# Transformer layer with gated attention, linear recurrence, routed experts and MLP

A Trainium2 kernel in raw Bass, and a series of changes to it. Each change is traced through the code, then its result is given.

Each engine runs `schedule`, which calls `body(b, q)` for b from -2 to B; one body works on batch b and also on early stages of batches b + 1 and b + 2, with the middle batches in a two-batch `Fori` loop. PE writes matmuls and transposes into the eight PSUM banks of `ps`, ACT and DVE read them out, and Pool does masking, inverse roots and some elementwise work in SBUF. The expert loop steps through E = 8 experts: PE's `up(e)` fills banks 0 to 2 or 3 to 5, ACT writes `lin` and `ga`, DVE forms `gc` and `act_t`, and `down(e)` accumulates into bank 7. All ordering between engines comes from semaphores: an instruction raises a `Signal` with `then_inc`, and a consumer waits for the value that `done(signal, batch, count)` computes.

## The inputs

The reference program's inputs, by name, type and shape:

~~~text
L0_attn_x: float32 [16, 512, 128]
L0_attn_ln1_g: float32 [128]
L0_attn_ln1_b: float32 [128]
L0_attn_WQ: float32 [128, 128]
L0_attn_bQ: float32 [128]
L0_attn_WK: float32 [128, 128]
L0_attn_bK: float32 [128]
L0_attn_WV: float32 [128, 128]
L0_attn_bV: float32 [128]
L0_attn_WO: float32 [128, 128]
L0_attn_bO: float32 [128]
L0_attn_Wg: float32 [128, 128]
L0_attn_bg: float32 [128]
L0_attn_A: float32 [64]
L0_attn_Bw: float32 [128, 64]
L0_attn_Cw: float32 [64, 128]
L0_attn_ln2_g: float32 [128]
L0_attn_ln2_b: float32 [128]
L0_attn_W1: float32 [128, 512]
L0_attn_b1: float32 [512]
L0_attn_W2: float32 [512, 128]
L0_attn_b2: float32 [128]
L0_ffn_norm_weight: float32 [128]
L0_ffn_gate_weight: bfloat16 [8, 128]
L0_ffn_gate_bias: bfloat16 [8]
L0_ffn_mlp1_weight: bfloat16 [8, 256, 128]
L0_ffn_mlp1_bias: bfloat16 [8, 256]
L0_ffn_mlp2_weight: bfloat16 [8, 128, 128]
L0_ffn_mlp2_bias: bfloat16 [8, 128]
~~~

## The kernel

This version passes the check below. Parts that the changes do not touch are left out, as marked.

~~~python
from contextlib import ExitStack
import numpy as np
import concourse.bass as bass
from concourse import mybir
ALU = mybir.AluOpType
ACT = mybir.ActivationFunctionType
AX = mybir.AxisListType
F32 = mybir.dt.float32
BF16 = mybir.dt.bfloat16
B, T, D = 16, 512, 128
P = 128
NT = T // P
H, DH = 16, 8
NPAIR = H // 2
HG = 4
NG = H // HG
NCH = NG * NT
N = 64
DFF = 512
NJ = DFF // P
E, I = 8, 128
VW = 32
NPART = 3
SHIFT = 6 * DH
EPS = 1e-5
LIMIT, ALPHA = 7.0, 1.702
G_LIMIT = float(LIMIT / (1.0 + np.exp(-ALPHA * LIMIT)))
SCALE = float(1.0 / np.sqrt(np.float32(DH)))
NEG = -1e30
TIE = -1e-37
CONSTS = 4
class Signal:
    def __init__(self, sem, per):
        self.sem, self.per = sem, per
def build(nc, a, out):
    with ExitStack() as ctx:
        def sb(name, shape, dt=F32):
            return ctx.enter_context(nc.sbuf_tensor(name, shape, dt))
        def signal(name, per):
            return Signal(ctx.enter_context(nc.semaphore(name)), per)
        ps = ctx.enter_context(nc.psum_tensor("ps", [P, 8, 512], F32))
        def bank(k):
            return ps[:, k, :]
        def bank_t(k):
            return ps[:, k, :].rearrange("p (t d) -> p t d", t=NT)
        def bank_bf2(k):
            return ps[:, k, :].bitcast(BF16)[:, T:]
        def bank_bf(k):
            return ps[:, k, :].bitcast(BF16)[:, 0:T]
# ... lines 50 to 101 left out
        NPT = 4
# ... lines 103 to 126 left out
        s1 = sb("s1", [P, NT, D])
        x1 = sb("x1", [P, NT, D])
        x1b = sb("x1b", [P, NT, D])
        st2 = sb("st2", [P, NT, 6])
        mv2 = sb("mv2", [P, NT, 2])
        v2t = sb("v2t", [P, NT])
        r3 = sb("r3", [P, NT])
        h2 = sb("h2", [P, NT, D])
        h2T = sb("h2T", [P, T])
        hid = sb("hid", [P, NJ, T])
        sres = sb("sres", [P, NT, D])
        ga = sb("ga", [P, 2, T])
        warm = sb("warm", [P, NT])
        lin = sb("lin", [P, 2, T])
        gc = sb("gc", [P, 2, T])
        act_t = sb("act_t", [P, 3, T])
        cb = sb("cb", [P, NT, D], BF16)
        z = sb("z", [P, NT, D], BF16)
        zth = sb("zth", [P, NT, D])
        ob = sb("ob", [P, NT, D])
        blank_set = signal("blank_set", 1)
        pool_set = signal("pool_set", 1)
        weights_in = signal("weights_in", 1)
        pad_in = signal("pad_in", 1)
        expert_ps = signal("expert_ps", 1)
# ... lines 152 to 241 left out
        def apart(eng, b):
            if not isinstance(b, int):
                eng.sem_inc(spare[eng], 1)
        def set_spare(eng, name):
            spare[eng] = ctx.enter_context(nc.semaphore(name))
        def done(signal, batch, count=None):
            value = batch * signal.per + (signal.per if count is None else count)
            if isinstance(value, int) and value <= 0:
                return consts.sem, CONSTS
            return signal.sem, value
        x_d = a["x"].rearrange("b (t p) d -> b p t d", p=P)
        o_d = out.rearrange("b (t p) d -> b p t d", p=P)
        def row_of(v):
            return v.rearrange("(o d) -> o d", o=1).broadcast_to([P, v.shape[0]])
        def col_of(v, n=1):
            return v.rearrange("(j p) -> p j", j=n)
        WEIGHTS = [
# ... lines 259 to 269 left out
        PADDED = [
# ... lines 271 to 274 left out
        BLANKS = [
# ... lines 276 to 279 left out
        ONES = [
# ... lines 281 to 283 left out
        qk_d = nc.dram_tensor("qk_parts", (2, P, 6, T), BF16, kind="Internal").ap()
        nm_d = nc.dram_tensor("minus_maxima", (NPART * H, T), BF16, kind="Internal").ap()
        def at(tensor, b):
            return tensor[b] if isinstance(b, int) else tensor[bass.ds(b, 1)].rearrange("o p t d -> (o p) t d")
        block = ctx.enter_context(nc.Block())
        def schedule(eng, body):
            for b in range(-2, 2):
                body(b, b % 2)
            with eng.Fori(1, B // 2 - 1) as pair:
                body(2 * pair, 0)
                body(2 * pair + 1, 1)
            for b in range(B - 2, B + 1):
                body(b, b % 2)
        def has(b, lo=0):
            return not isinstance(b, int) or lo <= b < B
        def all_set(eng):
            for s, n in ((blank_set, len(BLANKS) + len(ONES)), (pool_set, 9), (weights_in, 16 * len(WEIGHTS)),
                         (pad_in, 16 * len(PADDED)), (expert_sb, 6), (consts, CONSTS)):
                eng.wait_ge(s.sem, n)
# ... lines 303 to 356 left out
        def _(pe):
# ... lines 358 to 421 left out
            def turn_out(b, g):
                pe.wait_ge(*done(ot_ok, b, g + 1))
                if g == 0:
                    pe.wait_ge(*done(cb_ok, b - 1))
                else:
                    pe.wait_ge(*done(ao_ok, b, g))
                for t in range(NT):
                    mm = nc.tensor.transpose(bank_t(7)[:, t], ot[:, P * t:P * (t + 1)], ident[:])
                mm.then_inc(ott_ps.sem, 1)
            def turn4(k, src):
                for t in range(NT):
                    mm = nc.tensor.transpose(k[:, P * t:P * (t + 1)], src(t), identb[:] if src(t).dtype == BF16 else ident[:])
                return mm
            def body(b, q):
                main, nxt, nx2 = has(b), has(b + 1), has(b + 2)
                for n in range(NCH + 4):
# ... lines 438 to 447 left out
                    if nx2 and n == NCH:
                        pe.wait_ge(*done(h0_ok, b + 2))
                        if main:
                            pe.wait_ge(*done(exp_ok, b, NCH))
                        else:
                            for s in (st_ok, qkr_ok, v_ok):
                                pe.wait_ge(*done(s, b + 1))
                        turn4(bank(0), lambda t: h0[:, t]).then_inc(hT_ps.sem, 1)
                    if nx2 and n == NCH + 2:
                        pe.wait_ge(*done(hT_ok, b + 2))
                        nc.tensor.matmul(bank(1), wq[:], hT[:], start=True, stop=True).then_inc(q_ps.sem, 1)
                        nc.tensor.matmul(bank(2), wk[:], hT[:], start=True, stop=True).then_inc(k_ps.sem, 1)
                if main:
                    turn_out(b, NG - 1)
                if nx2:
                    nc.tensor.matmul(bank(0), bw[:], hT[:], start=True, stop=True).then_inc(u_ps.sem, 1)
                    for t in range(NT):
                        mm = nc.tensor.matmul(bank_t(3)[:, t], hT[:, P * t:P * (t + 1)], wv[:], start=True, stop=True)
                    mm.then_inc(v_ps.sem, 1)
                if nxt:
# ... lines 468 to 472 left out
                    pe.wait_ge(*done(route, b + 1))
                    turn4(bank_bf2(5), lambda t: cp[:, t]).then_inc(cT_ps.sem, 1)
                if nx2:
                    if not main:
# ... lines 477 to 480 left out
                if main:
# ... lines 482 to 491 left out
                    pe.wait_ge(*done(ao_ok, b, NG))
                    turn4(bank(7), lambda t: ao[:, t]).then_inc(aoT_ps.sem, 1)
                def up(e):
                    k = 3 * (e % 2)
                    if e < 2 and nx2:
                        for s in ((st_ok, qkr_ok), (v_ok, gpre_ok))[e]:
                            pe.wait_ge(*done(s, b + 2))
                    if e == 1:
                        pe.wait_ge(*done(s1_ok, b))
                    elif e >= 2:
                        pe.wait_ge(*done(ga_ok, b, e - 1))
                        pe.wait_ge(*done(gc_ok, b, e - 1))
                    for s in range(2):
                        nc.tensor.matmul(bank(k + s), m1[:, e, s], nfT[:, q], start=True, stop=True)
                    nc.tensor.matmul(bank(k + 2), sel[:, e], cT[:, q], start=True, stop=True).then_inc(up_ps.sem, 1)
                def down(e):
                    pe.wait_ge(*done(act_ok, b, e + 1))
                    for t in range(NT):
                        mm = nc.tensor.matmul(bank_t(7)[:, t], act_t[:, e % 3, P * t:P * (t + 1)], m2[:, e], start=False,
                                              stop=e == E - 1, skip_group_check=True)
                    mm.then_inc(down_ps.sem, 1)
                def router():
                    turn4(bank_bf(6), lambda t: nf[:, t]).then_inc(nfT_ps.sem, 1)
                def logits():
                    pe.wait_ge(*done(nfn_ok, b + 2))
                    for t in range(NT):
                        mm = nc.tensor.matmul(bank(6)[:, T // 2 + E * t:T // 2 + E * (t + 1)], nfn[:, P * t:P * (t + 1)], gw[:], start=True, stop=True)
                    mm.then_inc(lg_ps.sem, 1)
                def mlp_up(j):
                    if j == 0:
                        pe.wait_ge(*done(h2T_ok, b))
                    elif j == 1:
                        pe.wait_ge(*done(ga_ok, b, E - 1))
                    elif j == 3:
                        pe.wait_ge(*done(gc_ok, b, E - 1))
                    nc.tensor.matmul(bank((6, 0, 1, 2)[j]), w1[:, P * j:P * (j + 1)], h2T[:], start=True, stop=True).then_inc(w1_ps.sem, 1)
                if main:
                    pe.wait_ge(*done(nfT_ok, b))
                    up(0)
                    pe.wait_ge(*done(aoT_ok, b))
                    for t in range(NT):
                        mm = nc.tensor.matmul(bank_t(6)[:, t], aoT[:, P * t:P * (t + 1)], wo[:], start=False, stop=True,
                                              skip_group_check=True)
                    mm.then_inc(wo_ps.sem, 1)
                    up(1)
                    for t in range(NT):
                        nc.tensor.matmul(bank_t(7)[:, t], cT[:, q, P * t:P * (t + 1)], b2st[:], start=t == 0,
                                         stop=False, skip_group_check=True)
                    for e in range(2, E):
                        up(e)
                        if e == 6:
                            pe.wait_ge(*done(h2_ok, b))
                            if nx2:
                                pe.wait_ge(*done(lg_ok, b + 2))
                            turn4(bank(6), lambda t: h2[:, t]).then_inc(h2T_ps.sem, 1)
                        if nx2 and e == 3:
                            pe.wait_ge(*done(nf_ok, b + 2))
                            pe.wait_ge(*done(t1_ok, b))
                            router()
                        if nx2 and e == 4:
                            logits()
                        down(e - 2)
                    mlp_up(0)
                    mlp_up(1)
                    down(E - 2)
                    mlp_up(2)
                    mlp_up(3)
                    down(E - 1)
# ... lines 560 to 573 left out
        def _(act):
# ... lines 575 to 578 left out
                nc.scalar.activation(dst, bank_bf(k), ACT.Copy).then_inc(expert_sb.sem, 1)
            all_set(act)
            def body(b, q):
                main, nxt, nx2 = has(b), has(b + 1), has(b + 2)
                if has(b - 1):
                    act.wait_ge(*done(z_ok, b - 1))
                    act.wait_ge(*done(w_ok, b - 2))
                    nc.scalar.activation(zth[:], z[:], ACT.Tanh, scale=0.5).then_inc(zth_ok.sem, 1)
                if nxt:
                    act.wait_ge(*done(gpre_ok, b + 1))
                    act.wait_ge(*done(x1_ok, b - 1))
                    nc.scalar.activation(gth[:, 1 - q], gpre[:], ACT.Tanh, scale=0.5).then_inc(gth_ok.sem, 1)
                if main:
                    nc.scalar.activation(warm[:], half[:], ACT.Exp)
                for n in range(NCH + 4):
                    if main and n < NCH:
                        act.wait_ge(*done(sT_ps, b, n + 1))
                        if n >= NPT:
                            act.wait_ge(*done(pv_ps, b, n - NPT + 1))
                        else:
                            act.wait_ge(*done(pv_ps, b - 1, NCH - NPT + n + 1))
                        w_q = 2 * P if n % NT < NT - 1 else P
                        src = ps[:, 2 * (n % 2):2 * (n % 2) + 2, :].rearrange("p c (r q) -> p (c r) q", r=2)[:, :, 0:w_q]
                        nc.scalar.activation(pt[:, n % NPT, :, 0:w_q], src, ACT.Exp, scale=SCALE).then_inc(exp_ok.sem, 1)
                    if main and n >= 6 and (n - 6) % NT == 0:
                        g = (n - 6) // NT
                        act.wait_ge(*done(pv_ps, b, NT * (g + 1)))
                        act.wait_ge(*done(ott_ps, b, g))
                        nc.scalar.activation(ot[:], bank(6), ACT.Copy).then_inc(ot_ok.sem, 1)
                    if nx2 and n == 7:
                        act.wait_ge(*done(xn_ok, b + 2))
                        act.wait_ge(*done(xc_copied, b))
                        nc.scalar.activation(xc[:, q], xn[:, q], ACT.Copy).then_inc(xc_ok.sem, 1)
                    if nx2 and 10 <= n < 10 + NT:
                        t = n - 10
                        act.wait_ge(*done(r2_step, b + 2))
                        act.wait_ge(*done(hT_ps, b + 1))
                        nc.scalar.activation(h0[:, t], xn[:, q, t], ACT.Copy, scale=r2[:, t:t + 1]).then_inc(h0_ok.sem, 1)
                    if nxt and n == 1:
                        act.wait_ge(*done(route, b + 1, 4))
                        nc.scalar.activation(ex[:], ld[:], ACT.Exp).then_inc(ex_ok.sem, 1)
                    if nx2 and n == NCH:
                        act.wait_ge(*done(hT_ps, b + 2))
                        act.wait_ge(*done(g_ps, b + 1))
                        nc.scalar.activation(hT[:], bank(0), ACT.Identity, bias=cols["ln1_b"][:], scale=cols["ln1_g"][:]).then_inc(hT_ok.sem, 1)
                    if main and n == NCH:
                        nc.scalar.activation(warm[:], half[:], ACT.Gelu_apprx_sigmoid)
                if nx2:
                    act.wait_ge(*done(stacks_in, b + 1))
                    for n, (signal_ps, dst, bias) in enumerate(((q_ps, qp, "bQ"), (k_ps, kp, "bK"))):
                        act.wait_ge(*done(signal_ps, b + 2))
                        nc.scalar.activation(dst[:, 0], bank(1 + n), ACT.Identity, bias=cols[bias][:]).then_inc(qkhi_ok.sem, 1)
                if nxt:
                    act.wait_ge(*done(nm_ps, b + 1))
                    act.wait_ge(*done(cT_ps, b + 1))
                    act.wait_ge(*done(shift_in, b))
                    nc.scalar.activation(nmT[:], bank_bf(5)[0:NPART * H, :], ACT.Copy).then_inc(nmT_ok.sem, 1)
                    act.wait_ge(*done(down_ps, b - 1))
                    nc.scalar.activation(cT[:, 1 - q], bank_bf2(5), ACT.Copy).then_inc(cT_ok.sem, 1)
                def router_in():
                    act.wait_ge(*done(nfT_ps, b + 2))
                    act.wait_ge(*done(nfT_ok, b + 1))
                    act.wait_ge(*done(lg_ps, b + 1))
                    nc.scalar.activation(nfn[:], bank_bf(6), ACT.Copy).then_inc(nfn_ok.sem, 1)
                if main:
                    act.wait_ge(*done(aoT_ps, b))
                    act.wait_ge(*done(wo_ps, b - 1))
                    nc.scalar.activation(aoT[:], bank(7), ACT.Copy).then_inc(aoT_ok.sem, 1)
                    for e in range(E):
                        act.wait_ge(*done(up_ps, b, e + 1))
                        if e >= 2:
                            act.wait_ge(*done(gc_ok, b, e - 1))
# ... lines 651 to 654 left out
                        else:
                            act.wait_ge(*done(act_ok, b - 1))
                        nc.scalar.activation(lin[:, e % 2], bank(3 * (e % 2) + 1), ACT.Identity, bias=mbias[:, e, 1:2]).then_inc(lin_ok.sem, 1)
                        nc.scalar.activation(ga[:, e % 2], bank(3 * (e % 2)), ACT.Gelu_apprx_sigmoid, bias=mbias[:, e, 0:1]).then_inc(ga_ok.sem, 1)
                        if nx2 and e == 3:
                            router_in()
                        if e == 6:
                            act.wait_ge(*done(h2T_ps, b))
                            act.wait_ge(*done(w1_ps, b - 1))
                            nc.scalar.activation(h2T[:], bank(6), ACT.Identity, bias=cols["ln2_b"][:], scale=cols["ln2_g"][:]).then_inc(h2T_ok.sem, 1)
                    for j, k in enumerate((6, 0, 1, 2)):
                        act.wait_ge(*done(w1_ps, b, j + 1))
                        if j == 0:
                            act.wait_ge(*done(w2_ps, b - 1))
                        nc.scalar.activation(hid[:, j], bank(k), ACT.Gelu, bias=b1c[:, j:j + 1]).then_inc(hid_ok.sem, 1)
                    act.wait_ge(*done(down_ps, b))
                    act.wait_ge(*done(z_ok, b - 1))
# ... lines 672 to 676 left out
        def _(dve):
# ... lines 678 to 683 left out
            dve.wait_ge(pad_in.sem, 16 * len(PADDED))
            nc.vector.tensor_scalar(ncw[0:N, :], cw[0:N, :], -1.0, None, ALU.mult).then_inc(consts.sem, 1)
            nc.vector.tensor_copy(mbias[:, :, 0:1], mb_b[:, :, 0:1]).then_inc(consts.sem, 1)
            nc.vector.tensor_scalar(mbias[:, :, 1:2], mb_b[:, :, 1:2], 1.0, None, ALU.add).then_inc(consts.sem, 1)
            nc.vector.tensor_copy(gbias[:], gbias_b[:]).then_inc(consts.sem, 1)
            all_set(dve)
            def finish(b, part):
                if part == 0:
                    dve.wait_ge(*done(zth_ok, b))
                    nc.vector.scalar_tensor_tensor(out=zth[:], in0=zth[:], scalar=1.0, in1=z[:], op0=ALU.add, op1=ALU.mult).then_inc(y_ok.sem, 1)
                else:
                    dve.wait_ge(*done(y_ok, b))
                    dve.wait_ge(*done(s_ok, b))
                    nc.vector.scalar_tensor_tensor(out=sres[:], in0=zth[:], scalar=0.5, in1=sres[:], op0=ALU.mult, op1=ALU.mult).then_inc(w_ok.sem, 1)
            def norm_stats(b, q, tiles):
                if tiles[0] == 0:
                    dve.wait_ge(*done(x_in, b))
                    dve.wait_ge(*done(mv_ok, b - 1))
                for t in tiles:
                    bn = nc.vector.bn_stats(stats[:, t], xl[:, q, t])
                bn.then_inc(stats_ok.sem, 1)
            def norm_moments(b):
                dve.wait_ge(*done(stats_ok, b))
                dve.wait_ge(*done(xn_ok, b - 1))
                apart(dve, b)
                for t in range(NT):
                    bn = nc.vector.bn_aggr(mv[:, t], stats[:, t])
                bn.then_inc(mv_ok.sem, 1)
            def norm_x(b, q, tiles):
                if tiles[0] == 0:
                    dve.wait_ge(*done(r1_step, b))
                    dve.wait_ge(*done(xn_copied, b - 2))
                for t in tiles:
                    ts = nc.vector.tensor_scalar(xn[:, q, t], xl[:, q, t], mv[:, t, 0:1], r1[:, t:t + 1], ALU.subtract, ALU.mult)
                ts.then_inc(xn_ok.sem, 1)
            def squares(b, q, tiles):
                if tiles[0] == 0:
                    dve.wait_ge(*done(xc_ok, b))
                    dve.wait_ge(*done(rs_step, b - 1))
                for t in tiles:
                    tr = nc.vector.tensor_tensor_reduce(junk[:, t], xc[:, q, t], xc[:, q, t], 1.0, 0.0, ALU.mult, ALU.add, sq[:, t:t + 1])
                tr.then_inc(sq_ok.sem, 1)
            def norm_f(b, q, tiles):
                if tiles[0] == 0:
                    dve.wait_ge(*done(rs_step, b))
                    dve.wait_ge(*done(nfT_ps, b - 1))
                for t in tiles:
                    ts = nc.vector.scalar_tensor_tensor(out=nf[:, t], in0=xc[:, q, t], scalar=rs[:, t:t + 1], in1=rows["nw"][:],
                                                        op0=ALU.mult, op1=ALU.mult)
                ts.then_inc(nf_ok.sem, 1)
            def route_rank(b):
                dve.wait_ge(*done(lg_ok, b))
                shape = [P, NT, E, E]
                nc.vector.tensor_tensor(dl[:], lg[:].unsqueeze(2).to_broadcast(shape), lg[:].unsqueeze(3).to_broadcast(shape),
                                        ALU.subtract).then_inc(route.sem, 1)
                nc.vector.tensor_reduce(lmax[:], lg[:], AX.X, ALU.max).then_inc(route.sem, 1)
                dve.wait_ge(*done(route, b, 2))
                nc.vector.tensor_tensor(bt[:], dl[:], tie[:].unsqueeze(1).to_broadcast(shape), ALU.is_gt).then_inc(route.sem, 1)
                nc.vector.tensor_tensor(ld[:], lg[:], lmax[:].unsqueeze(2).to_broadcast([P, NT, E]), ALU.subtract).then_inc(route.sem, 1)
                dve.wait_ge(*done(route, b, 4))
                nc.vector.tensor_reduce(rank[:], bt[:], AX.X, ALU.add).then_inc(route.sem, 1)
            def route_mix(b, part):
                if part == 0:
                    dve.wait_ge(*done(route, b, 5))
                    dve.wait_ge(*done(ex_ok, b))
                    nc.vector.scalar_tensor_tensor(out=exs[:], in0=rank[:], scalar=2.0, in1=ex[:], op0=ALU.is_lt, op1=ALU.mult).then_inc(route.sem, 1)
                    dve.wait_ge(*done(route, b, 6))
                    nc.vector.tensor_reduce(zs[:], exs[:], AX.X, ALU.add).then_inc(route.sem, 1)
                elif part == 1:
                    dve.wait_ge(*done(route, b, 7))
                    nc.vector.reciprocal(zr[:], zs[:]).then_inc(route.sem, 1)
                    dve.wait_ge(*done(route, b, 8))
                    nc.vector.tensor_tensor(cmb[:], exs[:], zr[:].unsqueeze(2).to_broadcast([P, NT, E]), ALU.mult).then_inc(route.sem, 1)
                elif part == 2:
                    dve.wait_ge(*done(route, b, 9))
                    dve.wait_ge(*done(cT_ps, b - 1))
                    nc.vector.tensor_copy(cp[:, :, 0:E], cmb[:]).then_inc(route.sem, 1)
                    dve.wait_ge(*done(route, b, 10))
                    nc.vector.tensor_tensor(cr[:], cmb[:], cp[:, :, 0:E], ALU.subtract).then_inc(route.sem, 1)
                else:
                    dve.wait_ge(*done(route, b, 11))
                    nc.vector.tensor_copy(cp[:, :, E:2 * E], cr[:]).then_inc(route.sem, 1)
                    dve.wait_ge(*done(route, b, 12))
                    nc.vector.tensor_tensor(cp[:, :, 2 * E:3 * E], cr[:], cp[:, :, E:2 * E], ALU.subtract).then_inc(route.sem, 1)
            def body(b, q):
                main, nxt, nx2 = has(b), has(b + 1), has(b + 2)
                def logits_in():
                    dve.wait_ge(*done(lg_ps, b + 2))
                    dve.wait_ge(*done(route, b + 1))
                    nc.vector.tensor_tensor(lg[:], bank(6)[:, T // 2:T // 2 + NT * E].rearrange("p (t e) -> p t e", e=E),
                                            gbias[:].unsqueeze(1).to_broadcast([P, NT, E]), ALU.add).then_inc(lg_ok.sem, 1)
                for n in range(NCH + 5):
# ... lines 776 to 801 left out
                    if nxt and n == NCH:
                        dve.wait_ge(*done(mx_ok, b + 1))
                        dve.wait_ge(*done(nm_ps, b))
                        nc.vector.tensor_scalar(nm[:, :, 0], mx[:], -1.0, None, ALU.mult).then_inc(nm_step.sem, 1)
                        dve.wait_ge(*done(nm_step, b + 1, 1))
                        nc.vector.scalar_tensor_tensor(out=mr[:], in0=mx[:], scalar=-1.0, in1=nm[:, :, 0], op0=ALU.mult, op1=ALU.subtract).then_inc(nm_step.sem, 1)
                        dve.wait_ge(*done(nm_step, b + 1, 2))
                        nc.vector.tensor_copy(nm[:, :, 1], mr[:]).then_inc(nm_step.sem, 1)
                        dve.wait_ge(*done(nm_step, b + 1, 3))
                        nc.vector.tensor_tensor(nm[:, :, 2], mr[:], nm[:, :, 1], ALU.subtract).then_inc(nm_step.sem, 1)
                    if main and n >= 8 and (n - 8) % NT == 0:
                        g = (n - 8) // NT
# ... lines 814 to 820 left out
                        nc.vector.tensor_tensor(ao[:, :, HG * DH * g:HG * DH * (g + 1)].rearrange("p t (h v) -> p t h v", v=DH),
                                                o[:, :, :, 0:DH], rz[:].unsqueeze(3).to_broadcast([P, NT, HG, DH]), ALU.mult).then_inc(ao_ok.sem, 1)
                if nx2:
                    for n, (hi, rest, bias) in enumerate(((qp, qr, "bQ"), (kp, kr, "bK"))):
                        dve.wait_ge(*done(qkhi_ok, b + 2, n + 1))
                        dve.wait_ge(*done(qklo_ok, b + 1, n + 1))
                        nc.vector.scalar_tensor_tensor(out=rest[:], in0=bank(1 + n), scalar=cols[bias][:], in1=hi[:, 0],
                                                       op0=ALU.add, op1=ALU.subtract).then_inc(qkr_ok.sem, 1)
                    dve.wait_ge(*done(v_ps, b + 2))
                    dve.wait_ge(*done(pv_ps, b))
                    shape = [P, NT, H, DH]
                    nc.vector.tensor_tensor(va[:, q, :, :, 0:DH], bank_t(3).rearrange("p t (h v) -> p t h v", v=DH),
                                            rows["bV"][:].rearrange("p (h v) -> p h v", v=DH).unsqueeze(1).to_broadcast(shape), ALU.add).then_inc(v_ok.sem, 1)
                    dve.wait_ge(*done(g_ps, b + 2))
                    dve.wait_ge(*done(gth_ok, b + 1))
                    nc.vector.tensor_tensor(gpre[:], bank_t(4), rows["bg"][:].unsqueeze(1).to_broadcast([P, NT, D]), ALU.add).then_inc(gpre_ok.sem, 1)
                if nx2:
                    dve.wait_ge(*done(u_ps, b + 2))
                    dve.wait_ge(*done(cw_ps, b))
                    nc.vector.tensor_tensor_scan(st[0:N, q], acol[0:N, :].to_broadcast([N, T]), bank(0)[0:N], 0.0, ALU.mult, ALU.add).then_inc(st_ok.sem, 1)
                if main:
                    dve.wait_ge(*done(cw_ps, b))
                    dve.wait_ge(*done(xn_copied, b))
                    nc.vector.tensor_tensor(s1[:], bank_t(5), xnr[:], ALU.add).then_inc(s1_ok.sem, 1)
                    def clip(e):
                        dve.wait_ge(*done(lin_ok, b, e + 1))
                        nc.vector.tensor_scalar(lin[:, e % 2], lin[:, e % 2], 1.0 - LIMIT, 1.0 + LIMIT, ALU.max, ALU.min).then_inc(clip_ok.sem, 1)
                    for e in range(E):
                        if e == 0:
                            clip(0)
                        dve.wait_ge(*done(ga_ok, b, e + 1))
                        if e >= 2:
                            dve.wait_ge(*done(act_ok, b, e - 1))
                        nc.vector.scalar_tensor_tensor(out=gc[:, e % 2], in0=ga[:, e % 2], scalar=G_LIMIT, in1=bank(3 * (e % 2) + 2),
                                                       op0=ALU.min, op1=ALU.mult).then_inc(gc_ok.sem, 1)
                        if 0 < e < E - 1:
                            clip(e + 1)
                        dve.wait_ge(*done(gc_ok, b, e + 1))
                        if e >= 3:
                            dve.wait_ge(*done(down_ps, b, e - 2))
                        else:
                            dve.wait_ge(*done(down_ps, b - 1))
                        dve.wait_ge(*done(clip_ok, b, e + 1))
                        nc.vector.tensor_tensor(act_t[:, e % 3], lin[:, e % 2], gc[:, e % 2], ALU.mult).then_inc(act_ok.sem, 1)
                        if e == 0:
                            dve.wait_ge(*done(wo_ps, b))
                            dve.wait_ge(*done(gth_ok, b))
                            dve.wait_ge(*done(x1b_ok, b - 1))
                            dve.wait_ge(*done(h2_ok, b - 1))
                            nc.vector.scalar_tensor_tensor(out=x1[:], in0=gth[:, q], scalar=1.0, in1=bank_t(6), op0=ALU.add, op1=ALU.mult).then_inc(t1_ok.sem, 1)
                            dve.wait_ge(*done(t1_ok, b))
                            dve.wait_ge(*done(s1_ok, b))
                            nc.vector.scalar_tensor_tensor(out=x1[:], in0=x1[:], scalar=0.5, in1=s1[:], op0=ALU.mult, op1=ALU.add).then_inc(x1_ok.sem, 1)
                            clip(1)
                        if e == 1:
                            dve.wait_ge(*done(x1_ok, b))
                            for t in range(NT):
                                bn = nc.vector.bn_stats(st2[:, t], x1[:, t])
                            bn.then_inc(st2_ok.sem, 1)
                            dve.wait_ge(*done(st2_ok, b))
                            apart(dve, b)
                            for t in range(NT):
                                bn = nc.vector.bn_aggr(mv2[:, t], st2[:, t])
                            bn.then_inc(mv2_ok.sem, 1)
                        if nx2 and e == 4:
                            logits_in()
                elif nx2:
                    logits_in()
                if nx2:
                    dve.wait_ge(*done(nfn_ok, b + 2))
                    nc.vector.tensor_copy(nfT[:, q], nfn[:]).then_inc(nfT_ok.sem, 1)
                    route_rank(b + 2)
                if main:
                    dve.wait_ge(*done(cb_ok, b))
                    dve.wait_ge(*done(xc_copied, b))
                    nc.vector.tensor_tensor(z[:], xcr[:], cb[:], ALU.add).then_inc(z_ok.sem, 1)
                if main:
                    dve.wait_ge(*done(w2_ps, b))
                    dve.wait_ge(*done(x1b_ok, b))
                    dve.wait_ge(*done(ob_ok, b - 1))
                    nc.vector.tensor_tensor(sres[:], bank_t(6), x1b[:], ALU.add).then_inc(s_ok.sem, 1)
            set_spare(dve, "dve_waited")
            schedule(dve, body)
        @block.gpsimd
        def _(pool):
            pool.wait_ge(blank_set.sem, len(BLANKS))
            sg = lambda i: i.then_inc(pool_set.sem, 1)
            for m in (ident, identb):
                sg(nc.gpsimd.affine_select(out=m[:], in_=m[:], compare_op=ALU.not_equal, fill=1.0, base=0, pattern=[[-1, P]], channel_multiplier=1))
            sg(nc.gpsimd.affine_select(out=mask[:, :, 0:P], in_=mask[:, :, 0:P], compare_op=ALU.is_ge, fill=NEG, base=-1, pattern=[[0, 2], [1, P]], channel_multiplier=-1))
            sg(nc.gpsimd.affine_select(out=mask[:, :, P:], in_=mask[:, :, P:], compare_op=ALU.is_ge, fill=NEG, base=0, pattern=[[0, 2], [-1, P]], channel_multiplier=1))
            sg(nc.gpsimd.affine_select(out=tie[:], in_=tie[:], compare_op=ALU.is_ge, fill=TIE, base=0, pattern=[[-1, E], [1, E]], channel_multiplier=0))
            for c in range(NPART):
                if c:
                    pool.wait_ge(pool_set.sem, 5 + c)
                sg(nc.gpsimd.affine_select(out=sel[:], in_=sel[:], compare_op=ALU.not_equal, fill=1.0, base=-E * c, pattern=[[-1, E], [0, P]], channel_multiplier=1))
            sg(nc.gpsimd.tensor_copy(vt[:], half[:]))
            all_set(pool)
            def inv_root(dst, tmp, src, scale, step, b, first, free):
                for s, sb_, c in free:
                    pool.wait_ge(*done(s, sb_, c))
                apart(pool, b)
                nc.gpsimd.tensor_scalar(tmp, src, scale, EPS, ALU.mult, ALU.add).then_inc(step.sem, 1)
                pool.wait_ge(*done(step, b, first + 1))
                nc.gpsimd.tensor_tensor(dst, tmp, half[:], ALU.pow).then_inc(step.sem, 1)
            def body(b, q):
                main, nxt, nx2 = has(b), has(b + 1), has(b + 2)
                for n in range(NCH + 1):
                    if main and n < NCH:
                        s = n % NPT
                        pool.wait_ge(*done(exp_ok, b, n + 1))
                        apart(pool, b)
                        sel1 = nc.gpsimd.affine_select(out=pt[:, s, :, 0:P], in_=pt[:, s, :, 0:P], compare_op=ALU.is_ge, fill=0.0, base=0,
# ... lines 934 to 938 left out
                    if n == 1 and has(b - 1):
                        pool.wait_ge(*done(w_ok, b - 1))
                        pool.wait_ge(*done(xr_in, b - 1))
                        pool.wait_ge(*done(out_st, b - 2))
                        nc.gpsimd.tensor_tensor(ob[:], sres[:], xr[:], ALU.add).then_inc(ob_ok.sem, 1)
                    if nx2 and n == 4:
                        pool.wait_ge(*done(mv_ok, b + 2))
                        inv_root(r1[:], r1t[:], mv[:, :, 1], 1.0, r1_step, b + 2, 0, ((xn_ok, b + 1, None),))
                    if nx2 and n == 6:
                        pool.wait_ge(*done(r1_step, b + 2))
                        nc.gpsimd.tensor_tensor(vv[:], mv[:, :, 1], r1[:], ALU.mult).then_inc(r2_step.sem, 1)
                        pool.wait_ge(*done(r2_step, b + 2, 1))
                        nc.gpsimd.tensor_tensor(vt[:], vv[:], r1[:], ALU.mult).then_inc(r2_step.sem, 1)
                        pool.wait_ge(*done(r2_step, b + 2, 2))
                        inv_root(r2[:], v2t[:], vt[:], 1.0, r2_step, b + 2, 2, ((h0_ok, b + 1, None),))
                    if nx2 and n == 10:
                        pool.wait_ge(*done(sq_ok, b + 2))
                        inv_root(rs[:], sqm[:], sq[:], 1.0 / D, rs_step, b + 2, 0, ((nf_ok, b + 1, None),))
                if nx2:
                    for n, (parts, rest) in enumerate(((qp, qr), (kp, kr))):
                        pool.wait_ge(*done(qkr_ok, b + 2, n + 1))
                        apart(pool, b)
                        nc.gpsimd.tensor_scalar(parts[:, 1], rest[:], 1.0, 0.0, ALU.mult, ALU.add).then_inc(qkmid_ok.sem, 1)
                        pool.wait_ge(*done(qkmid_ok, b + 2, n + 1))
                        nc.gpsimd.tensor_tensor(parts[:, 2], rest[:], parts[:, 1], ALU.subtract).then_inc(qklo_ok.sem, 1)
                if main:
                    pool.wait_ge(*done(mv2_ok, b))
                    inv_root(r3[:], r3t[:], mv2[:, :, 1], 1.0, r3_step, b, 0, ((h2_ok, b - 1, None),))
                    pool.wait_ge(*done(r3_step, b))
                    pool.wait_ge(*done(h2T_ps, b - 1))
                    apart(pool, b)
                    for t in range(NT):
                        ts = nc.gpsimd.tensor_scalar(h2[:, t], x1[:, t], mv2[:, t, 0:1], r3[:, t:t + 1], ALU.subtract, ALU.mult)
                    ts.then_inc(h2_ok.sem, 1)
                    pool.wait_ge(*done(s_ok, b - 1))
                    nc.gpsimd.tensor_tensor(x1b[:], x1[:], rows["b2"][:].unsqueeze(1).to_broadcast([P, NT, D]), ALU.add).then_inc(x1b_ok.sem, 1)
            r3t = sb("r3t", [P, NT])
            set_spare(pool, "pool_waited")
            schedule(pool, body)
_NAMES = {
    "x": "L0_attn_x", "ln1_g": "L0_attn_ln1_g", "ln1_b": "L0_attn_ln1_b", "WQ": "L0_attn_WQ", "bQ": "L0_attn_bQ",
    "WK": "L0_attn_WK", "bK": "L0_attn_bK", "WV": "L0_attn_WV", "bV": "L0_attn_bV", "WO": "L0_attn_WO",
    "bO": "L0_attn_bO", "Wg": "L0_attn_Wg", "bg": "L0_attn_bg", "A": "L0_attn_A", "Bw": "L0_attn_Bw",
    "Cw": "L0_attn_Cw", "ln2_g": "L0_attn_ln2_g", "ln2_b": "L0_attn_ln2_b", "W1": "L0_attn_W1", "b1": "L0_attn_b1",
    "W2": "L0_attn_W2", "b2": "L0_attn_b2", "norm_weight": "L0_ffn_norm_weight", "gate_weight": "L0_ffn_gate_weight",
    "gate_bias": "L0_ffn_gate_bias", "mlp1_weight": "L0_ffn_mlp1_weight", "mlp1_bias": "L0_ffn_mlp1_bias",
    "mlp2_weight": "L0_ffn_mlp2_weight", "mlp2_bias": "L0_ffn_mlp2_bias",
}
def kernel(**inputs):
    import concourse.bacc as bacc
    from concourse.bass_utils import run_bass_kernel_spmd as run
    nc = bacc.Bacc("TRN2", target_bir_lowering=False, num_devices=1)
    arrays, args = {}, {}
    for short, name in _NAMES.items():
        v = np.ascontiguousarray(inputs[name])
        arrays[name] = v
        args[short] = nc.dram_tensor(name, v.shape, mybir.dt.from_np(v.dtype), kind="ExternalInput").ap()
    out = nc.dram_tensor("out", (B, T, D), F32, kind="ExternalOutput").ap()
    build(nc, args, out)
    return run(nc, [arrays], core_ids=[0]).results[0]["out"]
~~~

## The check

Each version is built for the chip and then run in the instruction-level simulator with its race detector on. The run must end, and the outputs must be finite and agree with the reference within bounds. A version can fail by a data race (a PSUM bank conflict among them), a semaphore race, a deadlock, NaN or inf, wrong values, a read of memory that it has not written, or a refusal by the build. The simulator fills memory that was never written with NaN and refuses most reads of bytes that still belong to an earlier tile.

## Change 1, to the kernel above

~~~diff
--- before.py
+++ after.py
@@ -136,7 +136,6 @@
         hid = sb("hid", [P, NJ, T])
         sres = sb("sres", [P, NT, D])
         ga = sb("ga", [P, 2, T])
-        warm = sb("warm", [P, NT])
         lin = sb("lin", [P, 2, T])
         gc = sb("gc", [P, 2, T])
         act_t = sb("act_t", [P, 3, T])
@@ -538,12 +537,12 @@
                         nc.tensor.matmul(bank_t(7)[:, t], cT[:, q, P * t:P * (t + 1)], b2st[:], start=t == 0,
                                          stop=False, skip_group_check=True)
                     for e in range(2, E):
-                        up(e)
                         if e == 6:
                             pe.wait_ge(*done(h2_ok, b))
                             if nx2:
                                 pe.wait_ge(*done(lg_ok, b + 2))
                             turn4(bank(6), lambda t: h2[:, t]).then_inc(h2T_ps.sem, 1)
+                        up(e)
                         if nx2 and e == 3:
                             pe.wait_ge(*done(nf_ok, b + 2))
                             pe.wait_ge(*done(t1_ok, b))
@@ -588,8 +587,6 @@
                     act.wait_ge(*done(gpre_ok, b + 1))
                     act.wait_ge(*done(x1_ok, b - 1))
                     nc.scalar.activation(gth[:, 1 - q], gpre[:], ACT.Tanh, scale=0.5).then_inc(gth_ok.sem, 1)
-                if main:
-                    nc.scalar.activation(warm[:], half[:], ACT.Exp)
                 for n in range(NCH + 4):
                     if main and n < NCH:
                         act.wait_ge(*done(sT_ps, b, n + 1))
@@ -621,8 +618,6 @@
                         act.wait_ge(*done(hT_ps, b + 2))
                         act.wait_ge(*done(g_ps, b + 1))
                         nc.scalar.activation(hT[:], bank(0), ACT.Identity, bias=cols["ln1_b"][:], scale=cols["ln1_g"][:]).then_inc(hT_ok.sem, 1)
-                    if main and n == NCH:
-                        nc.scalar.activation(warm[:], half[:], ACT.Gelu_apprx_sigmoid)
                 if nx2:
                     act.wait_ge(*done(stacks_in, b + 1))
                     for n, (signal_ps, dst, bias) in enumerate(((q_ps, qp, "bQ"), (k_ps, kp, "bK"))):
@@ -630,9 +625,9 @@
                         nc.scalar.activation(dst[:, 0], bank(1 + n), ACT.Identity, bias=cols[bias][:]).then_inc(qkhi_ok.sem, 1)
                 if nxt:
                     act.wait_ge(*done(nm_ps, b + 1))
-                    act.wait_ge(*done(cT_ps, b + 1))
                     act.wait_ge(*done(shift_in, b))
                     nc.scalar.activation(nmT[:], bank_bf(5)[0:NPART * H, :], ACT.Copy).then_inc(nmT_ok.sem, 1)
+                    act.wait_ge(*done(cT_ps, b + 1))
                     act.wait_ge(*done(down_ps, b - 1))
                     nc.scalar.activation(cT[:, 1 - q], bank_bf2(5), ACT.Copy).then_inc(cT_ok.sem, 1)
                 def router_in():
@@ -842,19 +837,16 @@
                     dve.wait_ge(*done(cw_ps, b))
                     dve.wait_ge(*done(xn_copied, b))
                     nc.vector.tensor_tensor(s1[:], bank_t(5), xnr[:], ALU.add).then_inc(s1_ok.sem, 1)
-                    def clip(e):
+                    for e in range(E):
+                        k = 3 * (e % 2)
+                        dve.wait_ge(*done(up_ps, b, e + 1))
                         dve.wait_ge(*done(lin_ok, b, e + 1))
                         nc.vector.tensor_scalar(lin[:, e % 2], lin[:, e % 2], 1.0 - LIMIT, 1.0 + LIMIT, ALU.max, ALU.min).then_inc(clip_ok.sem, 1)
-                    for e in range(E):
-                        if e == 0:
-                            clip(0)
                         dve.wait_ge(*done(ga_ok, b, e + 1))
                         if e >= 2:
                             dve.wait_ge(*done(act_ok, b, e - 1))
-                        nc.vector.scalar_tensor_tensor(out=gc[:, e % 2], in0=ga[:, e % 2], scalar=G_LIMIT, in1=bank(3 * (e % 2) + 2),
+                        nc.vector.scalar_tensor_tensor(out=gc[:, e % 2], in0=ga[:, e % 2], scalar=G_LIMIT, in1=bank(k + 2),
                                                        op0=ALU.min, op1=ALU.mult).then_inc(gc_ok.sem, 1)
-                        if 0 < e < E - 1:
-                            clip(e + 1)
                         dve.wait_ge(*done(gc_ok, b, e + 1))
                         if e >= 3:
                             dve.wait_ge(*done(down_ps, b, e - 2))
@@ -871,7 +863,6 @@
                             dve.wait_ge(*done(t1_ok, b))
                             dve.wait_ge(*done(s1_ok, b))
                             nc.vector.scalar_tensor_tensor(out=x1[:], in0=x1[:], scalar=0.5, in1=s1[:], op0=ALU.mult, op1=ALU.add).then_inc(x1_ok.sem, 1)
-                            clip(1)
                         if e == 1:
                             dve.wait_ge(*done(x1_ok, b))
                             for t in range(NT):
@@ -882,7 +873,13 @@
                             for t in range(NT):
                                 bn = nc.vector.bn_aggr(mv2[:, t], st2[:, t])
                             bn.then_inc(mv2_ok.sem, 1)
-                        if nx2 and e == 4:
+                        if e == 4:
+                            dve.wait_ge(*done(r3_step, b))
+                            dve.wait_ge(*done(h2T_ps, b - 1))
+                            for t in range(NT):
+                                ts = nc.vector.tensor_scalar(h2[:, t], x1[:, t], mv2[:, t, 0:1], r3[:, t:t + 1], ALU.subtract, ALU.mult)
+                            ts.then_inc(h2_ok.sem, 1)
+                        if nx2 and e == 5:
                             logits_in()
                 elif nx2:
                     logits_in()
@@ -964,12 +961,6 @@
                 if main:
                     pool.wait_ge(*done(mv2_ok, b))
                     inv_root(r3[:], r3t[:], mv2[:, :, 1], 1.0, r3_step, b, 0, ((h2_ok, b - 1, None),))
-                    pool.wait_ge(*done(r3_step, b))
-                    pool.wait_ge(*done(h2T_ps, b - 1))
-                    apart(pool, b)
-                    for t in range(NT):
-                        ts = nc.gpsimd.tensor_scalar(h2[:, t], x1[:, t], mv2[:, t, 0:1], r3[:, t:t + 1], ALU.subtract, ALU.mult)
-                    ts.then_inc(h2_ok.sem, 1)
                     pool.wait_ge(*done(s_ok, b - 1))
                     nc.gpsimd.tensor_tensor(x1b[:], x1[:], rows["b2"][:].unsqueeze(1).to_broadcast([P, NT, D]), ALU.add).then_inc(x1b_ok.sem, 1)
             r3t = sb("r3t", [P, NT])
~~~

It removes the `warm` activations, moves `h2` from Pool to DVE, inlines `clip`, shifts `logits_in()` to `e == 5`, puts `up(e)` after the `h2` transposes, and delays ACT's `cT_ps` wait. Two things are to be checked: whether ACT's `nmT` read of bank 5 stays apart from PE's `cp` transposes, and whether DVE reaches `h2_ok` and `lg_ok` without needing `up(6)`.

PE's `turn4(bank_bf2(5), lambda t: cp[:, t]).then_inc(cT_ps.sem, 1)` writes bf16 columns 512 to 1023 of bank 5. ACT's `nmT` copy reads `bank_bf(5)[0:NPART * H, :]`, columns 0 to 511 on partitions 0 to 47. The bytes are disjoint, but they share one 2 KiB bank and the first two quadrants, and the PSUM page of the Trainium skill makes a PE write and an ACT read collide per bank and quadrant. Ahead of the copy ACT now waits for `nm_ps` of b + 1 and `shift_in` of b. The `cp` transposes raise `cT_ps`, whose wait stands after the copy. PE's printed wait before them is on `route`, which DVE raises, so it does not hold them back for ACT. A left-out wait for `nmT_ok` of b + 1 there would deadlock the kernel above, where the copy waits for `cT_ps`. PE may write bank 5 during ACT's read: a data race.

At the second place, DVE raises `h2_ok` at `e == 4` and `lg_ok` at `e == 5`. The inlined clip asks `up_ps` and `lin_ok` for at most 6 there, which `up(5)` and ACT's `lin` for e = 5 supply. `up(6)` is not needed.

Verdict: it fails with a data race.

Result: the version failed with a data race.

~~~text
PsumBankConflict: PSUM bank conflict (core 0): Activation READ(ps) and the earlier PE WRITE(ps) both use PSUM bank 5, partitions 0-31, and nothing orders them: the earlier instruction is PE instruction #162 and engine Activation is only synchronized with PE instructions through #158. Two engines may not access one 2048-byte PSUM bank within the same 32-partition quadrant at the same time, reads included and whether or not their bytes overlap (here partitions 0-127 on PE and 0-47 on Activation): the bank is one single-ported RAM per partition and the hardware does not arbitrate. On trn2 the NEFF runs to completion and NRT reports TRAINIUM_NC_ERROR_TYPE_PSUM_COLLISION (NRT_EXEC_COMPLETED_WITH_ERR, code 1004), a colliding read can return corrupted data and a colliding Activation or DVE write is mostly dropped; measured for every pairing of a PE write, an Activation read or write and a DVE read or write in one block, clean across quadrants and across banks. Order the two with a semaphore wait, or put them on different banks. (neuron-cc's scheduler fences such pairs, in a pass concourse does not run; Tile serializes the accesses to each PSUM bank.)
[cut]
~~~

## Change 2, to the kernel above

~~~diff
--- before.py
+++ after.py
@@ -882,7 +882,13 @@
                             for t in range(NT):
                                 bn = nc.vector.bn_aggr(mv2[:, t], st2[:, t])
                             bn.then_inc(mv2_ok.sem, 1)
-                        if nx2 and e == 4:
+                        if e == 4:
+                            dve.wait_ge(*done(r3_step, b))
+                            dve.wait_ge(*done(h2T_ps, b - 1))
+                            for t in range(NT):
+                                ts = nc.vector.tensor_scalar(h2[:, t], x1[:, t], mv2[:, t, 0:1], r3[:, t:t + 1], ALU.subtract, ALU.mult)
+                            ts.then_inc(h2_ok.sem, 1)
+                        if nx2 and e == 5:
                             logits_in()
                 elif nx2:
                     logits_in()
@@ -964,12 +970,6 @@
                 if main:
                     pool.wait_ge(*done(mv2_ok, b))
                     inv_root(r3[:], r3t[:], mv2[:, :, 1], 1.0, r3_step, b, 0, ((h2_ok, b - 1, None),))
-                    pool.wait_ge(*done(r3_step, b))
-                    pool.wait_ge(*done(h2T_ps, b - 1))
-                    apart(pool, b)
-                    for t in range(NT):
-                        ts = nc.gpsimd.tensor_scalar(h2[:, t], x1[:, t], mv2[:, t, 0:1], r3[:, t:t + 1], ALU.subtract, ALU.mult)
-                    ts.then_inc(h2_ok.sem, 1)
                     pool.wait_ge(*done(s_ok, b - 1))
                     nc.gpsimd.tensor_tensor(x1b[:], x1[:], rows["b2"][:].unsqueeze(1).to_broadcast([P, NT, D]), ALU.add).then_inc(x1b_ok.sem, 1)
             r3t = sb("r3t", [P, NT])
~~~

It moves the computation of `h2` from Pool to DVE at `e == 4` of the expert loop and shifts `logits_in()` from `e == 4` to `e == 5`. Two things are to be checked: whether DVE's `h2` is ordered after Pool's `r3` and PE's previous read of `h2`, and whether DVE reaches `logits_in()` without needing anything PE issues after its `lg_ok` wait.

DVE waits for `done(r3_step, b)`, the batch's full count, before its four `tensor_scalar` instructions. The last step of Pool's `inv_root` is the `pow` that writes `r3`, and Pool started it only after `mv2_ok` of b, so `mv2` has landed too. `mv2_ok` is raised at `e == 1`, before DVE's wait at `e == 4`, so no circle forms. `done(h2T_ps, b - 1)` is raised by PE's transposes of the previous `h2`. `h2_ok` still rises once per batch, and Pool rewrites `r3` only after `h2_ok` of b - 1. The order holds.

PE's `lg_ok` wait stands at `e == 6`, after `up(6)`. Before `logits_in()` at `e == 5`, DVE runs `clip(6)`, which asks `lin_ok` for 7. ACT gives that after `up(6)` and ahead of its own `h2T_ps` wait. `up(6)` asks `gc_ok` for 5, raised by DVE at `e == 4` ahead of `h2`. `down_ps` 3 and `lg_ps` come from `down(2)` and `logits()` at PE's `e == 4`. Everything needed precedes the `lg_ok` wait.

Verdict: it passes the check.

Result: the version passed the check.

## Change 3, on top of change 2

~~~diff
--- before.py
+++ after.py
@@ -903,7 +903,6 @@
                 if main:
                     dve.wait_ge(*done(w2_ps, b))
                     dve.wait_ge(*done(x1b_ok, b))
-                    dve.wait_ge(*done(ob_ok, b - 1))
                     nc.vector.tensor_tensor(sres[:], bank_t(6), x1b[:], ALU.add).then_inc(s_ok.sem, 1)
             set_spare(dve, "dve_waited")
             schedule(dve, body)
@@ -970,6 +969,12 @@
                 if main:
                     pool.wait_ge(*done(mv2_ok, b))
                     inv_root(r3[:], r3t[:], mv2[:, :, 1], 1.0, r3_step, b, 0, ((h2_ok, b - 1, None),))
+                    pool.wait_ge(*done(r3_step, b))
+                    pool.wait_ge(*done(h2T_ps, b - 1))
+                    apart(pool, b)
+                    for t in range(NT):
+                        ts = nc.gpsimd.tensor_scalar(h2[:, t], x1[:, t], mv2[:, t, 0:1], r3[:, t:t + 1], ALU.subtract, ALU.mult)
+                    ts.then_inc(h2_ok.sem, 1)
                     pool.wait_ge(*done(s_ok, b - 1))
                     nc.gpsimd.tensor_tensor(x1b[:], x1[:], rows["b2"][:].unsqueeze(1).to_broadcast([P, NT, D]), ALU.add).then_inc(x1b_ok.sem, 1)
             r3t = sb("r3t", [P, NT])
~~~

It drops DVE's `ob_ok` wait before the `sres` write and adds a Pool computation of `h2` with its own `h2_ok` increment, beside the DVE one. Two things are to be checked: whether Pool's read of `sres` into `ob` is ordered before that write by another wait, and whether `h2_ok` counts and writes to `h2` stay consistent for every waiter.

Pool's `nc.gpsimd.tensor_tensor(ob[:], sres[:], xr[:], ALU.add)` for batch b - 1 stands at `n == 1` of body b, and `x1b` ends that body. By the GPSIMD page of the Trainium skill each Pool core finishes its share of one instruction before the next. So `x1b_ok` of b, which DVE still awaits before writing `sres`, follows that read, and the first place holds.

For `h2`, DVE at `e == 4` waits for `r3_step` of b and `h2T_ps` of b - 1. Pool waits for the same two and writes the same four tiles right after the `pow` that raises `r3_step`. In batch 0 the `h2T_ps` wait reduces to `consts`. DVE is thus ordered after `pow` and after nothing later on Pool, so the two writes of `h2[:, 0]` are unordered: a data race.

A second fault is the count: `h2_ok` reaches 2 in batch 0, all that PE awaits in batch 1, so those transposes can start early. The two writes already clash in batch 0.

Verdict: it fails with a data race.

Result: the version failed with a data race.

~~~text
RaceCondition: Single-core race (core 0)
WRITE(h2) without proper synchronization with prior op WRITE(h2) which is Pool instruction #81, but this WRITE is only synchronized with Pool instructions through #80.
Prior Instruction I-6942 :  PL TensorScalarPtr wait:S[consts]>=4 out=[dt.float32@h2_set:[[512, 128], [1, 128]]] in=[dt.float32@x1_set:[[512, 128], [1, 128]], dt.float32@mv2_set:[[8, 128], [1, 1]], dt.float32@r3_set:[[4, 128], [1, 1]]] op0=AluOpType.subtract reverse0=False op1=AluOpType.mult reverse1=False apply_transpose=False is_tensor_scalar_addr=False is_scalar_tensor_tensor=False is_tensor_tensor_scan=False negate_second_output=False 
[cut]
~~~

## Change 4, on top of change 2

~~~diff
--- before.py
+++ after.py
@@ -136,7 +136,6 @@
         hid = sb("hid", [P, NJ, T])
         sres = sb("sres", [P, NT, D])
         ga = sb("ga", [P, 2, T])
-        warm = sb("warm", [P, NT])
         lin = sb("lin", [P, 2, T])
         gc = sb("gc", [P, 2, T])
         act_t = sb("act_t", [P, 3, T])
@@ -544,6 +543,7 @@
                             if nx2:
                                 pe.wait_ge(*done(lg_ok, b + 2))
                             turn4(bank(6), lambda t: h2[:, t]).then_inc(h2T_ps.sem, 1)
+                        up(e)
                         if nx2 and e == 3:
                             pe.wait_ge(*done(nf_ok, b + 2))
                             pe.wait_ge(*done(t1_ok, b))
@@ -588,8 +588,6 @@
                     act.wait_ge(*done(gpre_ok, b + 1))
                     act.wait_ge(*done(x1_ok, b - 1))
                     nc.scalar.activation(gth[:, 1 - q], gpre[:], ACT.Tanh, scale=0.5).then_inc(gth_ok.sem, 1)
-                if main:
-                    nc.scalar.activation(warm[:], half[:], ACT.Exp)
                 for n in range(NCH + 4):
                     if main and n < NCH:
                         act.wait_ge(*done(sT_ps, b, n + 1))
@@ -621,8 +619,6 @@
                         act.wait_ge(*done(hT_ps, b + 2))
                         act.wait_ge(*done(g_ps, b + 1))
                         nc.scalar.activation(hT[:], bank(0), ACT.Identity, bias=cols["ln1_b"][:], scale=cols["ln1_g"][:]).then_inc(hT_ok.sem, 1)
-                    if main and n == NCH:
-                        nc.scalar.activation(warm[:], half[:], ACT.Gelu_apprx_sigmoid)
                 if nx2:
                     act.wait_ge(*done(stacks_in, b + 1))
                     for n, (signal_ps, dst, bias) in enumerate(((q_ps, qp, "bQ"), (k_ps, kp, "bK"))):
@@ -842,19 +838,16 @@
                     dve.wait_ge(*done(cw_ps, b))
                     dve.wait_ge(*done(xn_copied, b))
                     nc.vector.tensor_tensor(s1[:], bank_t(5), xnr[:], ALU.add).then_inc(s1_ok.sem, 1)
-                    def clip(e):
+                    for e in range(E):
+                        k = 3 * (e % 2)
+                        dve.wait_ge(*done(up_ps, b, e + 1))
                         dve.wait_ge(*done(lin_ok, b, e + 1))
                         nc.vector.tensor_scalar(lin[:, e % 2], lin[:, e % 2], 1.0 - LIMIT, 1.0 + LIMIT, ALU.max, ALU.min).then_inc(clip_ok.sem, 1)
-                    for e in range(E):
-                        if e == 0:
-                            clip(0)
                         dve.wait_ge(*done(ga_ok, b, e + 1))
                         if e >= 2:
                             dve.wait_ge(*done(act_ok, b, e - 1))
-                        nc.vector.scalar_tensor_tensor(out=gc[:, e % 2], in0=ga[:, e % 2], scalar=G_LIMIT, in1=bank(3 * (e % 2) + 2),
+                        nc.vector.scalar_tensor_tensor(out=gc[:, e % 2], in0=ga[:, e % 2], scalar=G_LIMIT, in1=bank(k + 2),
                                                        op0=ALU.min, op1=ALU.mult).then_inc(gc_ok.sem, 1)
-                        if 0 < e < E - 1:
-                            clip(e + 1)
                         dve.wait_ge(*done(gc_ok, b, e + 1))
                         if e >= 3:
                             dve.wait_ge(*done(down_ps, b, e - 2))
@@ -871,7 +864,6 @@
                             dve.wait_ge(*done(t1_ok, b))
                             dve.wait_ge(*done(s1_ok, b))
                             nc.vector.scalar_tensor_tensor(out=x1[:], in0=x1[:], scalar=0.5, in1=s1[:], op0=ALU.mult, op1=ALU.add).then_inc(x1_ok.sem, 1)
-                            clip(1)
                         if e == 1:
                             dve.wait_ge(*done(x1_ok, b))
                             for t in range(NT):
~~~

It deletes `warm` and its activations, adds an `up(e)` call after the `e == 6` transposes in PE's expert loop, and inlines `clip` with an `up_ps` wait. Two things are to be checked: whether `up_ps` rises per batch by what its waiters expect, and whether each clip of `lin` falls between ACT's write and the `act_t` product.

PE's loop keeps `up(e)` at its top and now calls it again after the `e == 6` block, so `up_ps` rises 2 + 12 = 14 times per batch while the waits count to 8. In batch 0, ACT's `lin` instruction for e = 2 waits for `up_ps` 3, reached by `up(0)`, `up(1)` and the first `up(2)`, and then reads bank 1. The second `up(2)` waits only for `ga_ok` and `gc_ok` of 1, which the first call already passed. PE goes straight on to write banks 0, 1 and 2 again. No wait separates its write of bank 1 from ACT's read. The rewritten sums are equal, yet a colliding read can return wrong data: a data race.

The surplus is a second fault: `up_ps` reaches 4 without `up(3)`, freeing ACT's wait for e = 3, but `lin` for e = 2 comes first. At the other place, each clip waits for `lin_ok` e + 1, and the `act_t` product waits for `clip_ok` e + 1, so the clip falls between them.

Verdict: it fails with a data race.

Result: the version failed with a data race.

~~~text
PsumBankConflict: PSUM bank conflict (core 0): Activation READ(ps) and the earlier PE WRITE(ps) both use PSUM bank 1, partitions 0-31, and nothing orders them: the earlier instruction is PE instruction #436 and engine Activation is only synchronized with PE instructions through #434. Two engines may not access one 2048-byte PSUM bank within the same 32-partition quadrant at the same time, reads included and whether or not their bytes overlap (here partitions 0-127 on PE and 0-127 on Activation): the bank is one single-ported RAM per partition and the hardware does not arbitrate. On trn2 the NEFF runs to completion and NRT reports TRAINIUM_NC_ERROR_TYPE_PSUM_COLLISION (NRT_EXEC_COMPLETED_WITH_ERR, code 1004), a colliding read can return corrupted data and a colliding Activation or DVE write is mostly dropped; measured for every pairing of a PE write, an Activation read or write and a DVE read or write in one block, clean across quadrants and across banks. Order the two with a semaphore wait, or put them on different banks. (neuron-cc's scheduler fences such pairs, in a pass concourse does not run; Tile serializes the accesses to each PSUM bank.)
[cut]
~~~
